# A change to a kernel

A Trainium2 kernel in Tile. Each change is traced through the code before it is run; then its result is given, and at the end why.

## The inputs

From the reference program:

~~~python
kernel_name = 'mk_conv_attn_hybrid_d4_conv_nchw96_39dfa1'
~~~

The reference program's inputs, by name, type and shape:

~~~text
x: float32 [16, 96, 56, 56]
L0_conv_w_pw1: float32 [576, 96]
L0_conv_bn1_g: float32 [576]
L0_conv_bn1_b: float32 [576]
L0_conv_bn1_m: float32 [576]
L0_conv_bn1_v: float32 [576]
L0_conv_w_dw: float32 [576, 1, 3, 3]
L0_conv_bnd_g: float32 [576]
L0_conv_bnd_b: float32 [576]
L0_conv_bnd_m: float32 [576]
L0_conv_bnd_v: float32 [576]
L0_conv_w_pw2: float32 [96, 576]
L0_conv_bn2_g: float32 [96]
L0_conv_bn2_b: float32 [96]
L0_conv_bn2_m: float32 [96]
L0_conv_bn2_v: float32 [96]
L0_conv_w_mask: float32 [1, 96]
L0_conv_b_mask: float32 [1]
L0_conv_w_sal: float32 [576, 96]
L0_conv_b_sal: float32 [576]
L1_conv_norm1_g: float32 [96]
L1_conv_norm1_b: float32 [96]
L1_conv_in_proj_w: float32 [192, 96]
L1_conv_conv_w: float32 [192, 1, 3, 3]
L1_conv_x_proj_w: float32 [4, 8, 192]
L1_conv_dt_projs_w: float32 [4, 192, 6]
L1_conv_dt_projs_b: float32 [4, 192]
L1_conv_A_logs: float32 [768, 1]
L1_conv_Ds: float32 [768]
L1_conv_out_norm_g: float32 [192]
L1_conv_out_norm_b: float32 [192]
L1_conv_out_proj_w: float32 [96, 192]
L1_conv_norm2_g: float32 [96]
L1_conv_norm2_b: float32 [96]
L1_conv_fc1_w: float32 [384, 96]
L1_conv_fc1_b: float32 [384]
L1_conv_fc2_w: float32 [96, 384]
L1_conv_fc2_b: float32 [96]
L2_attn_w1: float32 [192, 96]
L2_attn_bn1_gamma: float32 [192]
L2_attn_bn1_beta: float32 [192]
L2_attn_bn1_mean: float32 [192]
L2_attn_bn1_var: float32 [192]
L2_attn_r: float32 [192, 192]
L2_attn_i: float32 [192, 192]
L2_attn_rb: float32 [192]
L2_attn_ib: float32 [192]
L2_attn_w2: float32 [96, 192]
L2_attn_bn2_gamma: float32 [96]
L2_attn_bn2_beta: float32 [96]
L2_attn_bn2_mean: float32 [96]
L2_attn_bn2_var: float32 [96]
L2_ffn_W1: float32 [384, 96]
L2_ffn_b1: float32 [384]
L2_ffn_W2: float32 [96, 384]
L2_ffn_b2: float32 [96]
L3_attn_w1: float32 [192, 96]
L3_attn_bn1_gamma: float32 [192]
L3_attn_bn1_beta: float32 [192]
L3_attn_bn1_mean: float32 [192]
L3_attn_bn1_var: float32 [192]
L3_attn_r: float32 [192, 192]
L3_attn_i: float32 [192, 192]
L3_attn_rb: float32 [192]
L3_attn_ib: float32 [192]
L3_attn_w2: float32 [96, 192]
L3_attn_bn2_gamma: float32 [96]
L3_attn_bn2_beta: float32 [96]
L3_attn_bn2_mean: float32 [96]
L3_attn_bn2_var: float32 [96]
L3_ffn_W1: float32 [384, 96]
L3_ffn_b1: float32 [384]
L3_ffn_W2: float32 [96, 384]
L3_ffn_b2: float32 [96]
~~~

## The kernel

This version passes the check below. Parts that the changes do not touch are left out, as marked.

~~~python
# ... lines 1 to 3 stand in the diff
import concourse.tile as tile
from concourse import mybir
from concourse.masks import make_identity
F32 = mybir.dt.float32
F16 = mybir.dt.float16
F8 = mybir.dt.float8e5
AF = mybir.ActivationFunctionType
ALU = mybir.AluOpType
AX = mybir.AxisListType
PSUM = bass.MemoryType.PSUM
B, C, S = 16, 96, 56
L = S * S
HID, DIN, MLP, FF = 576, 192, 384, 384
HW = 192
R = 6
P = 128
T = 448
NT = L // T
ROWS = T // S
Q = 112
# ... lines 24 to 32 stand in the diff
    out = np.zeros((n * P,) + v.shape[1:], v.dtype)
    out[: v.shape[0]] = v
    return np.ascontiguousarray(np.moveaxis(out.reshape((n, P) + v.shape[1:]), 0, 1))
def by_scan(a):
    cols = []
    for f, s in ((0, 1), (2, 3)):
        cols += [a[f, :P], a[s, :P], np.concatenate([a[f, P:], a[s, P:]])]
    return np.ascontiguousarray(np.stack(cols, axis=1))
ROW = {0: 0, 2: 6, 1: 64, 3: 70}
ROW_BC = {0: 12, 2: 14, 1: 76, 3: 78}
ROW_ONE = 32
NROW = 80
TILES = [((0, P),), ((1, P),), ((0, 64), (1, 64)), ((2, P),), ((3, P),), ((2, 64), (3, 64))]
def packed(x):
    f = np.float32
    o = {"x": x["x"].reshape(B, C, L)}
    cat = np.concatenate
    def g(layer):
        return lambda name: np.asarray(x[f"{layer}_{name}"])
    w = g("L0_conv")
    o["l0_w1"] = w("w_pw1").T
    o["l0_w2"] = rows128(w("w_pw2").T, 5)
    o["l0_dw"] = rows128(w("w_dw").reshape(HID, 9), 5)
    bn = [w(f"{n}_{v}") for n in ("bn1", "bnd") for v in "gbmv"]
    o["l0_bn"] = np.moveaxis(rows128(np.stack(bn, 1), 5), 2, 1)
    o["l0_bn2"] = np.stack([w(f"bn2_{v}") for v in "gbmv"], 1)
    o["l0_mask"] = np.repeat(w("w_mask").T, C, 1)
    o["l0_bmask"] = np.repeat(w("b_mask")[None], C, 0)
    o["l0_sal"] = cat([w("w_sal").T, w("b_sal")[None]])
    w = g("L1_conv")
    o["l1_n1"] = np.stack([w("norm1_g"), w("norm1_b")], 1)
    o["l1_n2"] = np.stack([w("norm2_g"), w("norm2_b")], 1)
    o["l1_no"] = rows128(np.stack([w("out_norm_g"), w("out_norm_b")], 1), 2)
    o["l1_in"] = w("in_proj_w").T
    cw = w("conv_w").reshape(DIN, 3, 3)
    mixed = cat([cw[P:], cw[P:].transpose(0, 2, 1)])
    o["l1_cw"] = np.stack([cw[:P], mixed], 1).reshape(P, 2, 9)
    xp = w("x_proj_w")
    plain = np.zeros((DIN, 64), f)
    turned = np.zeros((DIN, 64), f)
    for k in range(4):
        to, base = (turned, 64) if k % 2 else (plain, 0)
        to[:, ROW[k] - base : ROW[k] - base + R] = xp[k, :R].T
        to[:, ROW_BC[k] - base : ROW_BC[k] - base + 2] = xp[k, R:].T
    o["l1_xp"] = np.stack([plain[:P], turned[:P]], 1)
    o["l1_xpm"] = cat([plain[P:], turned[P:]])
    wdt = np.zeros((NROW, 6, P), f)
    one = np.zeros((2, NROW, 6, P), f)
    for i, halves in enumerate(TILES):
        at = 0
        for k, n in halves:
            d = slice(0, P) if n == P else slice(P, DIN)
            cols = slice(at, at + n)
            wdt[ROW[k] : ROW[k] + R, i, cols] = w("dt_projs_w")[k, d].T
            wdt[ROW_ONE, i, cols] = w("dt_projs_b")[k, d]
            for j in range(2):
                one[j, ROW_BC[k] + j, i, cols] = 1.0
            at += n
    o["l1_dt"], o["k_b"], o["k_c"] = wdt, one[0], one[1]
    o["k_one"] = np.zeros((NROW, 1), f)
    o["k_one"][ROW_ONE] = 1.0
    o["l1_a"] = by_scan(w("A_logs").reshape(4, DIN))
    o["l1_d"] = rows128(w("Ds").reshape(4, DIN).T, 2)
    o["l1_out"] = rows128(w("out_proj_w").T, 2)
    o["l1_fc1"] = w("fc1_w").T
    o["l1_fc1b"] = rows128(w("fc1_b"), 3)
    o["l1_fc2"] = rows128(w("fc2_w").T, 3)
    o["l1_fc2b"] = w("fc2_b")[:, None]
# ... lines 101 to 132 stand in the diff
    return {k: np.ascontiguousarray(v if v.dtype == f else v.astype(f)) for k, v in o.items()}
class Phase:
    def __init__(self, ctx, tc, src, name):
        self.tc, self.nc, self.src = tc, tc.nc, src
        pool = lambda n, b, **k: ctx.enter_context(tc.tile_pool(name=f"{name}_{n}", bufs=b, **k))
        self.const, self.work, self.pool = pool("c", 1), pool("w", 2), pool
        self.dma_turn = 0
    def c(self, shape, name, dtype=F32):
        return self.const.tile(shape, dtype, tag=name, name=name)
    def dma(self, out, in_):
        self.dma_turn ^= 1
        (self.nc.sync if self.dma_turn else self.nc.gpsimd).dma_start(out, in_)
    def load(self, name):
        a = self.src[name]
        t = self.c(list(a.shape), name)
        self.dma(t, a)
        return t
    def loads(self, *names):
        return [self.load(n) for n in names]
    def folded_bn(self, gbmv, shape, name):
        nc = self.nc
        gm, b, m, v = gbmv
        half = self.c(shape, f"{name}_h")
        nc.vector.memset(half, -0.5)
        s, t = self.c(shape, f"{name}_s"), self.c(shape, f"{name}_t")
        nc.vector.tensor_scalar(t, v, EPS, None, ALU.add)
        nc.gpsimd.tensor_tensor(s, t, half, ALU.pow)
        nc.vector.tensor_tensor(s, s, gm, ALU.mult)
        nc.vector.tensor_tensor(t, m, s, ALU.mult)
        nc.vector.tensor_tensor(t, b, t, ALU.subtract)
        return s, t
    def norm_constants(self):
        nc = self.nc
        self.ident = self.c([P, P], "ident")
        make_identity(nc, self.ident)
        self.ones = self.c([Q, P], "ones")
        nc.vector.memset(self.ones, 1.0)
        self.nhalf = self.c([Q, NQ], "nhalf")
        nc.vector.memset(self.nhalf, -0.5)
    def norm(self, m, parts, outs, ps):
        nc = self.nc
        cm, inv = self.cmat[m], self.inv[m]
        sizes = [p.shape[0] for p in parts]
        cs, sqs = [], []
        for j, n in enumerate(sizes):
            pc = ps.tile([P, 512], F32, tag="ps", name="pc")
            for i, p in enumerate(parts):
                nc.tensor.matmul(
                    pc[:n, :T], cm[: sizes[i], i, P * j : P * j + n], p,
                    start=i == 0, stop=i == len(parts) - 1,
                )
            c = self.work.tile([P, T], F32, tag=f"ln_c{j}", name="ln_c")[:n]
            nc.scalar.copy(c, pc[:n, :T])
            sq = self.work.tile([P, T], F32, tag=f"ln_s{j}", name="ln_s")[:n]
            nc.scalar.activation(sq, pc[:n, :T], AF.Square)
            cs.append(c)
            sqs.append(sq)
        yield
        pv = ps.tile([P, 512], F32, tag="ps", name="pv")
        for q in range(NQ):
            for i, sq in enumerate(sqs):
                nc.tensor.matmul(
                    pv[:Q, q : q + 1], sq[:, Q * q : Q * q + Q], inv[: sizes[i]],
                    start=i == 0, stop=i == len(sqs) - 1,
                )
        v = self.work.tile([Q, NQ], F32, tag="ln_v", name="ln_v")
        nc.vector.tensor_scalar(v, pv[:Q, :NQ], EPS, None, ALU.add)
        r = self.work.tile([Q, NQ], F32, tag="ln_r", name="ln_r")
        nc.gpsimd.tensor_tensor(r, v, self.nhalf, ALU.pow)
        d = self.work.tile([Q, NQ, Q], F32, tag="ln_d", name="ln_d")
        nc.gpsimd.tensor_tensor(
            d,
            self.ident[:Q, :Q].unsqueeze(1).to_broadcast([Q, NQ, Q]),
            r.unsqueeze(2).to_broadcast([Q, NQ, Q]),
            ALU.mult,
        )
        yield
        n = max(sizes)
        pr = ps.tile([P, 512], F32, tag="ps", name="pr")
        nc.tensor.matmul(pr[:n, :T], self.ones[:, :n], d.rearrange("p q t -> p (q t)"), start=True, stop=True)
        for c, out, k in zip(cs, outs or cs, sizes, strict=True):
            narrow = {"saturate": False} if out.dtype == F8 else {}
            nc.vector.tensor_tensor(out, c, pr[:k, :T], ALU.mult, **narrow)
        return outs or cs
def together(*lanes):
    lanes = list(lanes)
    while lanes:
        lanes = [lane for lane in lanes if next(lane, lane) is not lane]
def image(ap):
    return ap.rearrange("c (h w) -> c h w", w=S)
def turned(ap):
    return ap.rearrange("c (h w) -> c w h", w=S)
def depthwise(nc, acc, padded, w):
    out = image(acc)
    for k in range(9):
        view = padded[:, k // 3 : k // 3 + S, k % 3 : k % 3 + S]
        if k == 0:
            nc.vector.tensor_scalar(out, view, w[:, 0:1], None, ALU.mult)
        else:
            nc.vector.scalar_tensor_tensor(out, view, w[:, k : k + 1], out, ALU.mult, ALU.add)
        yield
def padded_images(ph, n):
    tiles = []
    for i in range(n):
        t = ph.c([P, S + 2, S + 2], f"pad{i}")
        ph.nc.gpsimd.memset(t, 0.0)
        tiles.append(t)
    return tiles
def layer0(ctx, tc, src, dst):
    ph = Phase(ctx, tc, src, "l0")
    nc, work = ph.nc, ph.work
    ps = ph.pool("ps", 8, space=PSUM)
    xs, accs, outs = ph.pool("x", 3), ph.pool("acc", 8), ph.pool("o", 3)
    w1, w2, dw, bn, bn2, mask, bmask, sal = ph.loads(
        "l0_w1", "l0_w2", "l0_dw", "l0_bn", "l0_bn2", "l0_mask", "l0_bmask", "l0_sal"
    )
    s1, t1 = ph.folded_bn([bn[:, i] for i in range(4)], [P, 5], "bn1")
    sd, td = ph.folded_bn([bn[:, i] for i in range(4, 8)], [P, 5], "bnd")
    s2, t2 = ph.folded_bn([bn2[:, i : i + 1] for i in range(4)], [C, 1], "bn2")
    nmask = ph.c([C, 1], "nmask")
    nc.vector.tensor_scalar(nmask, bmask, -1.0, None, ALU.mult)
    ident, ones = ph.c([P, P], "ident"), ph.c([P, P], "ones")
    make_identity(nc, ident)
    nc.vector.memset(ones, 1.0)
    pads = padded_images(ph, 3)
    for b in range(B):
        x = xs.tile([C, L], F32, tag="x", name="x")
        nc.sync.dma_start(x, src["x"][b])
        total = work.tile([C, 1], F32, tag="total", name="total")
        nc.vector.tensor_reduce(total, x, AX.X, ALU.add)
        mean = work.tile([C + 1, 1], F32, tag="mean", name="mean")
        nc.vector.memset(mean, 1.0)
        nc.vector.tensor_scalar(mean[:C], total, 1.0 / L, None, ALU.mult)
        wide = work.tile([C + 1, P], F32, tag="wide", name="wide")
        nc.vector.tensor_scalar(wide, ones[: C + 1], mean, None, ALU.mult)
        row = work.tile([P, HID], F32, tag="row", name="row")
        for h in range(2):
            cols = slice(h * HID // 2, (h + 1) * HID // 2)
            p = ps.tile([P, 512], F32, tag="ps", name="p_sal")
            nc.tensor.matmul(p[:, : HID // 2], wide, sal[:, cols], start=True, stop=True)
            nc.scalar.activation(row[:, cols], p[:, : HID // 2], AF.Sigmoid)
        col = work.tile([P, 5], F32, tag="col", name="col")
        above = work.tile([P, 5], F32, tag="above", name="above")
        nc.vector.memset(above, 0.0)
        for j, n in enumerate(SIZES):
            own = work.tile([P, P], F32, tag="own", name="own")
# ... lines 279 to 282 left out
            more = work.tile([P, HID], F32, tag="more", name="more")
# ... lines 284 to 294 left out
        for j, n in enumerate(SIZES):
            pad = pads[(b * len(SIZES) + j) % len(pads)]
            for t in range(NT):
                p = ps.tile([P, 512], F32, tag="ps", name="p1")
                nc.tensor.matmul(p[:n, :T], w1[:, P * j : P * j + n], x[:, T * t : T * t + T], start=True, stop=True)
                nc.scalar.activation(
                    pad[:n, 1 + ROWS * t : 1 + ROWS * t + ROWS, 1 : 1 + S], image(p[:n, :T]), AF.Relu,
                    bias=t1[:n, j : j + 1], scale=s1[:n, j : j + 1],
# ... lines 303 to 307 left out
        for t in range(NT):
            cols = slice(T * t, T * t + T)
            p = ps.tile([P, 512], F32, tag="ps", name="p2")
# ... lines 311 to 314 left out
            pm = ps.tile([P, 512], F32, tag="ps", name="pm")
# ... lines 316 to 320 left out
def layer1(ctx, tc, src, given, dst):
    ph = Phase(ctx, tc, src, "l1")
    nc, work = ph.nc, ph.work
    ps, ps2 = ph.pool("ps", 4, space=PSUM), ph.pool("ps2", 4, space=PSUM)
# ... lines 325 to 329 left out
    ph.cmat = {m: ph.load(f"k_c{m}") for m in (C, DIN)}
    ph.inv = {m: ph.load(f"k_i{m}") for m in (C, DIN)}
    win, n1, n2, no, cw, xp, xpm, wdt, kb, kc, kone, alog, ds, wout, fc1, fc1b, fc2, fc2b = ph.loads(
# ... lines 333 to 336 left out
    p = ps.tile([P, 512], F32, tag="ps", name="p_b")
    nc.tensor.matmul(p[:, 0:1], win[:, :P], n1[:, 1:2], start=True, stop=True)
    for half in range(2):
# ... lines 340 to 343 left out
    p = ps.tile([P, 512], F32, tag="ps", name="p_b")
# ... lines 345 to 348 left out
    p = ps.tile([P, 512], F32, tag="ps", name="p_b")
# ... lines 350 to 361 left out
    def load(b):
        x = xs.tile([C, L], F32, tag="x", name="x")
        nc.sync.dma_start(x, given[b])
        return x
    def front(x, made):
        xn = big(us, C, "xn")
        for t in range(NT):
            cols = slice(T * t, T * t + T)
            yield from ph.norm(C, [x[:, cols]], [xn[:, cols]], ps2)
        for j in range(2):
            for t in range(NT):
                yield
                p = ps2.tile([P, 512], F32, tag="ps", name="p_in")
                if j == 0:
                    nc.tensor.matmul(p[:, :T], win[:, :P], xn[:, T * t : T * t + T], start=True, stop=True)
                else:
                    nc.tensor.matmul(p[:64, :T], win[:, P:], xn[:, T * t : T * t + T], start=True, stop=True)
                    nc.tensor.matmul(
                        p[64:, :T], win[:, P:], turned(xn)[:, ROWS * t : ROWS * t + ROWS], start=True, stop=True
                    )
                nc.scalar.activation(
                    pad[:, 1 + ROWS * t : 1 + ROWS * t + ROWS, 1 : 1 + S], image(p[:, :T]), AF.Identity,
                    bias=b_in[:, j : j + 1],
                )
            u = big(us, P, f"u{j}")
            yield from depthwise(nc, u, pad, cw[:, j])
            nc.scalar.activation(u, u, AF.Silu)
            made.append(u)
# ... lines 390 to 392 left out
        for t in range(NT):
            cols = slice(T * t, T * t + T)
            nc.gpsimd.tensor_copy(image(u0t[:, cols]), turned(u0)[:, ROWS * t : ROWS * t + ROWS])
            yield
            p = ps2.tile([P, 512], F32, tag="ps", name="p_x")
            nc.tensor.matmul(p[:64, :T], xp[:, 0], u0[:, cols], start=True, stop=False)
            nc.tensor.matmul(p[:64, :T], xpm[:64], um[:64, cols], start=False, stop=True)
            nc.tensor.matmul(p[64:NROW, :T], xp[:, 1, : NROW - 64], u0t[:, cols], start=True, stop=False)
            nc.tensor.matmul(p[64:NROW, :T], xpm[64:, : NROW - 64], um[64:, cols], start=False, stop=True)
            nc.scalar.activation(proj[:, cols], p[:NROW, :T], AF.Identity, bias=kone)
    def scanned(u0, um, u0t, proj):
        def steps(group, i):
            pds = []
            e, g = (steep.tile([P, 2, T], F32, tag=n, name=n) for n in ("e", "g"))
            for k, t in enumerate(group):
                pd = ps2.tile([P, 512], F32, tag="ps", name="pd")[:, :T]
                nc.tensor.matmul(pd, wdt[:, i], proj[:, T * t : T * t + T], start=True, stop=True)
                nc.scalar.activation(e[:, k], pd, AF.Abs)
                pds.append(pd)
            n = len(group)
            nc.scalar.activation(e[:, :n], e[:, :n], AF.Exp, scale=-1.0)
            nc.scalar.activation(g[:, :n], e[:, :n], AF.Ln, bias=1.0)
            return pds, e, g
        before = {}
        def scan(group, i, made):
            u, y, add = scans[i]
            back = i >= 3
            for k, t in enumerate(group):
                cols = slice(T * t, T * t + T)
                pd, e, g = made[0][k], made[1][:, k], made[2][:, k]
                one = chunk("one")
                nc.scalar.activation(one, e, AF.Identity, bias=1.0)
                nc.vector.scalar_tensor_tensor(g, one, -1.0, g, ALU.add, ALU.subtract)
                nc.gpsimd.tensor_tensor(e, e, g, ALU.subtract)
                dt = e
                nc.vector.scalar_tensor_tensor(dt, pd, 0.0, e, ALU.max, ALU.add)
                pb, pc = (ps.tile([P, 512], F32, tag="ps", name=n)[:, :T] for n in ("pb", "pcc"))
                for p, w in ((pb, kb), (pc, kc)):
                    nc.tensor.matmul(p, w[:, i], proj[:, cols], start=True, stop=True)
                a = chunk("a")
                nc.scalar.activation(a, dt, AF.Exp, scale=aneg[:, i : i + 1])
                bb = chunk("bb")
                nc.gpsimd.tensor_tensor(bb, dt, u[:, cols], ALU.mult)
                nc.vector.tensor_tensor(bb, bb, pb, ALU.mult)
                h = chunk("h")
                if back:
                    first = before[i][:, 0:1] if i in before else 0.0
                    nc.vector.tensor_tensor_scan(h[:, ::-1], a[:, ::-1], bb[:, ::-1], first, ALU.mult, ALU.add)
                else:
                    first = before[i][:, T - 1 : T] if i in before else 0.0
                    nc.vector.tensor_tensor_scan(h, a, bb, first, ALU.mult, ALU.add)
                before[i] = h
                if add:
                    hc = chunk("hc")
                    nc.vector.tensor_tensor(hc, h, pc, ALU.mult)
                    nc.gpsimd.tensor_tensor(y[:, cols], y[:, cols], hc, ALU.add)
                else:
                    nc.vector.tensor_tensor(y[:, cols], h, pc, ALU.mult)
# ... lines 451 to 453 left out
        for i in (1, 4, 0, 3, 2, 5):
            order = list(range(NT))[:: -1 if i >= 3 else 1]
            units += [(order[k : k + 2], i) for k in range(0, NT, 2)]
        made = steps(*units[0])
        for (group, i), after in zip(units, units[1:] + [None], strict=True):
            ahead = steps(*after) if after else None
            if i == 2 and 2 not in scans:
                nc.vector.scalar_tensor_tensor(y0, u0, dsum[:, 0:1], y0, ALU.mult, ALU.add)
                nc.gpsimd.tensor_tensor(image(y0), image(y0), turned(y0t), ALU.add)
                ym = big(ys, P, "ym")
                scans |= {2: (um, ym, False), 5: (um, ym, True)}
            scan(group, i, made)
            made = ahead
        y1 = ym[:64]
        nc.vector.scalar_tensor_tensor(y1, um[:64], dsum[:64, 1:2], y1, ALU.mult, ALU.add)
        other = big(ys, 64, "other")
        nc.scalar.copy(image(other), turned(ym[64:]))
        nc.gpsimd.tensor_tensor(y1, y1, other, ALU.add)
        return y0, y1
    def back(b, x, y0, y1, chunks, ps):
        for t in chunks:
            cols = slice(T * t, T * t + T)
            yn = yield from ph.norm(DIN, [y0[:, cols], y1[:, cols]], None, ps)
            yield
            p = ps.tile([P, 512], F32, tag="ps", name="p_o")
            for j, n in enumerate((P, 64)):
                nc.tensor.matmul(p[:C, :T], wout[:n, j], yn[j], start=j == 0, stop=j == 1)
            z = work.tile([C, T], F32, tag="z", name="z", bufs=3)
            nc.vector.scalar_tensor_tensor(z, p[:C, :T], b_out, x[:, cols], ALU.add, ALU.add)
            yield
            (zn,) = yield from ph.norm(C, [z], None, ps)
            yield
            hid = work.tile([P, 3, T], F32, tag="hid", name="hid")
            for j in range(3):
                p = ps.tile([P, 512], F32, tag="ps", name="p_f")
                nc.tensor.matmul(p[:, :T], fc1[:, P * j : P * j + P], zn, start=True, stop=True)
                nc.scalar.activation(hid[:, j], p[:, :T], AF.Gelu, bias=b_fc1[:, j : j + 1])
            yield
            p = ps.tile([P, 512], F32, tag="ps", name="p_g")
            for j in range(3):
                nc.tensor.matmul(p[:C, :T], fc2[:, j], hid[:, j], start=j == 0, stop=j == 2)
            nc.vector.scalar_tensor_tensor(z, p[:C, :T], fc2b, z, ALU.add, ALU.add)
            nc.gpsimd.tensor_tensor(z, z, x[:, cols], ALU.add)
            nc.sync.dma_start(dst[b][:, cols], z)
            yield
    x, made = load(0), []
    together(front(x, made))
    for b in range(B):
        later = load(b + 1) if b + 1 < B else None
        y0, y1 = scanned(*made)
        made = []
        together(
            back(b, x, y0, y1, range(0, NT, 2), ps), back(b, x, y0, y1, range(1, NT, 2), ps2),
# ... lines 507 to 667 stand in the diff
    nc = bacc.Bacc("TRN2", target_bir_lowering=False, num_devices=1)
    arrays = {f"in_{k}": v for k, v in packed(inputs).items()}
    src = {k[3:]: nc.dram_tensor(k, v.shape, F32, kind="ExternalInput").ap() for k, v in arrays.items()}
    out = nc.dram_tensor("out", (B, C, L), F32, kind="ExternalOutput").ap()
    between = [nc.dram_tensor(f"x{i}", (B, C, L), F32, kind="Internal").ap() for i in (1, 2)]
    for layer, ends in (
        (layer0, (between[0],)), (layer1, (between[0], between[1])), (layers23, (between[1], out)),
    ):
        with tile.TileContext(nc) as tc, ExitStack() as ctx:
            layer(ctx, tc, src, *ends)
    r = run_bass_kernel_spmd(nc, [arrays], core_ids=[0])
    return r.results[0]["out"].reshape(B, C, S, S)
~~~

## The check

Each version is built for the chip and then run in the instruction-level simulator with its race detector on. The run must end, and the outputs must be finite and agree with the reference within bounds. A version can fail by a data race, a semaphore race, a deadlock, NaN or inf, wrong values, a read of memory that it has not written, or a refusal by the build. The simulator fills memory that was never written with NaN and refuses most reads of bytes that still belong to an earlier tile. Tile gives a tile its slot at its first write; tiles of one tag take their slots in the order in which the code first writes them, while other ready work may be reordered; a deadlock over slots is found when the kernel is built.

## Change 1, to the kernel above

~~~diff
--- before.py
+++ after.py
@@ -1,3 +1,4 @@
+import heapq
 import numpy as np
 from contextlib import ExitStack
 import concourse.bass as bass
@@ -24,9 +25,8 @@
 NQ = T // Q
 EPS = 1e-5
 TOPK = 288
-G = 4
-NG = S // G
-DG = 8
+M = 28
+KH = 32
 SIZES = [128, 128, 128, 128, 64]
 def rows128(v, n):
     v = np.asarray(v)
@@ -101,32 +101,38 @@
     for i, n in enumerate((2, 3)):
         w = g(f"L{n}_attn")
         half = lambda v: np.moveaxis(v.reshape((2, C) + v.shape[1:]), 0, 1)
+        three = lambda v: np.moveaxis(cat([v, v]).reshape((3, P) + v.shape[1:]), 0, 1)
         o[f"a{i}_w1"] = half(w("w1"))
         o[f"a{i}_bn1"] = half(np.stack([w(f"bn1_{v}") for v in ("gamma", "beta", "mean", "var")], 1))
-        turn = [np.diagonal(w("r")), np.diagonal(w("i"))]
-        o[f"a{i}_z"] = np.repeat(np.stack(turn), S, 0)
-        o[f"a{i}_b"] = np.zeros((2 * S, HW), f)
-        o[f"a{i}_b"][0], o[f"a{i}_b"][S] = w("rb"), w("ib")
-        o[f"a{i}_w2"] = half(w("w2").T)
+        turn = [np.diagonal(w("r")), np.diagonal(w("i")), w("rb"), w("ib")]
+        o[f"a{i}_z"] = np.moveaxis(three(np.stack(turn, 1)), 2, 1)
+        o[f"a{i}_w2"] = three(w("w2").T).transpose(2, 1, 0)
         o[f"a{i}_bn2"] = np.stack([w(f"bn2_{v}") for v in ("gamma", "beta", "mean", "var")], 1)
         w = g(f"L{n}_ffn")
         o[f"f{i}_w1"] = w("W1").T
         o[f"f{i}_b1"] = rows128(w("b1"), 3)
         o[f"f{i}_w2"] = rows128(w("W2").T, 3)
-        o[f"f{i}_b2"] = w("b2")[:, None]
+        o[f"f{i}_b2"] = np.repeat(w("b2")[None], Q, 0)
     n = np.arange(S, dtype=np.float64)
     short = 2 * np.pi * np.outer(n, n) / S
-    long = 2 * np.pi / L * n[:, None, None] * (n[None, :, None] + S * n[None, None, :])
     def ahead(t):
         c, s = np.cos(t), np.sin(t)
         return cat([cat([c, -s], -1), cat([s, c], -1)], 0)
     def back(t):
         c, s = np.cos(t), np.sin(t)
         return cat([cat([c, s], -1), cat([-s, c], -1)], 0)
-    o["k_f1"] = ahead(short) / S
-    o["k_f2"] = ahead(long)
+    o["k_f2"] = ahead(short)
     o["k_f3"] = back(short)
-    o["k_f4"] = back(long)[:, :, :S] / S
+    f1, f4 = np.zeros((S, 2, M, 2, 2, KH)), np.zeros((2, 2, KH, M, S, 2))
+    k1 = np.arange(S // 2 + 1)
+    weight = np.where((k1 == 0) | (k1 == S // 2), 0.5, 1.0) / S
+    for j in range(2):
+        for m in range(M):
+            t = 2 * np.pi / L * np.outer(S * n + 28 * j + m, k1)
+            f1[:, j, m, j, 0, : len(k1)], f1[:, j, m, j, 1, : len(k1)] = np.cos(t) / S, -np.sin(t) / S
+            f4[j, 0, : len(k1), m, :, j] = (weight * np.cos(t)).T
+            f4[j, 1, : len(k1), m, :, j] = (-weight * np.sin(t)).T
+    o["k_f1"], o["k_f4"] = f1.reshape(Q, M, P), f4.reshape(P, M, Q)
     for m in (C, DIN):
         o[f"k_c{m}"] = rows128(np.eye(m) - 1.0 / m, -(-m // P))
         o[f"k_i{m}"] = np.full((P, 1), 1.0 / m)
@@ -507,161 +513,307 @@
             *([front(later, made)] if b + 1 < B else []),
         )
         x = later
+def in_order(*tasks):
+    heap, count, now = [], 0, 0.0
+    for t in tasks:
+        heapq.heappush(heap, (0.0, count, t, None))
+        count += 1
+    while heap:
+        ready, _, t, parent = heapq.heappop(heap)
+        now = max(now, ready)
+        got = next(t, None)
+        if got is None:
+            if parent is None:
+                continue
+            parent[1] -= 1
+            if parent[1]:
+                continue
+            t, parent, ready = parent[0], parent[2], now
+        elif isinstance(got, list):
+            up = [t, len(got), parent]
+            for child in got:
+                heapq.heappush(heap, (now, count, child, up))
+                count += 1
+            continue
+        else:
+            now += got[0]
+            ready = now + got[1]
+        heapq.heappush(heap, (ready, count, t, parent))
+        count += 1
 def layers23(ctx, tc, src, given, dst):
     ph = Phase(ctx, tc, src, "l2")
     nc, work = ph.nc, ph.work
-    ps = ph.pool("ps", 2, space=PSUM)
-    pairs = ph.pool("ps2", 3, space=PSUM)
+    pairs = ph.pool("ps2", 4, space=PSUM)
     ts, dram = ph.pool("t", 2), ph.pool("d", 2, space=bass.MemoryType.DRAM)
-    pair = lambda name: pairs.tile([P, 2, 512], F32, tag="ps2", name=name)
-    K2 = 2 * S
-    ph.norm_constants()
-    ph.cmat, ph.inv = {C: ph.load(f"k_c{C}")}, {C: ph.load(f"k_i{C}")}
+    pair = lambda name, cell=P: pairs.tile([P, 1024 // cell, cell], F32, tag="ps2", name=name)
+    ident = ph.c([P, P], "ident")
+    make_identity(nc, ident)
+    nhalf = ph.c([Q, 16], "nhalf")
+    nc.vector.memset(nhalf, -0.5)
     f1, f2, f3, f4 = ph.loads("k_f1", "k_f2", "k_f3", "k_f4")
     weights = []
+    stage, used = work.tile([P, L], F32, tag="x", name="stage", bufs=1), 0
+    def staged(shape, name=None):
+        nonlocal used
+        n = int(np.prod(shape[1:]))
+        a = stage[: shape[0], used : used + n]
+        used += n
+        if len(shape) == 3:
+            a = a.rearrange("p (j n) -> p j n", j=shape[1])
+        if name:
+            ph.dma(a, src[name])
+        return a
     for i in range(2):
-        w = {n: ph.load(f"{n[0]}{i}_{n[1:]}") for n in (
-            "aw1", "abn1", "az", "ab", "aw2", "abn2", "fw1", "fb1", "fw2", "fb2")}
+        w = {n: ph.load(f"{n[0]}{i}_{n[1:]}") for n in ("abn1", "az", "abn2", "fb1")}
+        for n in ("aw1", "aw2", "fw1", "fw2", "fb2"):
+            name = f"{n[0]}{i}_{n[1:]}"
+            w[n] = staged(src[name].shape, name)
         s, t = ph.folded_bn([w["abn1"][:, :, k] for k in range(4)], [C, 2], f"bn1_{i}")
-        wide = ph.c([C, 2, C + 1], f"wide{i}")
+        wide = staged([C, 2, C + 1])
+        mean = ph.c([C, 2], f"wmean{i}")
         first = ph.c([C + 1, HW], f"first{i}")
+        nc.vector.tensor_reduce(mean, w["aw1"], AX.X, ALU.add)
+        nc.vector.tensor_scalar(mean, mean, 1.0 / C, None, ALU.mult)
         for h in range(2):
-            nc.vector.tensor_scalar(wide[:, h, :C], w["aw1"][:, h], s[:, h : h + 1], None, ALU.mult)
+            nc.vector.tensor_scalar(
+                wide[:, h, :C], w["aw1"][:, h], mean[:, h : h + 1], s[:, h : h + 1], ALU.subtract, ALU.mult
+            )
             nc.vector.tensor_copy(wide[:, h, C:], t[:, h : h + 1])
-            p = ps.tile([P, 512], F32, tag="ps", name="p_w")
-            nc.tensor.transpose(p[: C + 1, :C], wide[:, h], ph.ident[:C, :C])
-            nc.vector.tensor_copy(first[:, C * h : C * h + C], p[: C + 1, :C])
+            p = pair("p_w")
+            nc.tensor.transpose(p[: C + 1, 0, :C], wide[:, h], ident[:C, :C])
+            nc.vector.tensor_copy(first[:, C * h : C * h + C], p[: C + 1, 0, :C])
         w["first"] = first
-        nc.vector.tensor_scalar(w["ab"], w["ab"], float(S), None, ALU.mult)
-        w["s2"], w["t2"] = ph.folded_bn([w["abn2"][:, k : k + 1] for k in range(4)], [C, 1], f"bn2_{i}")
+        w["az2"] = ph.c([P, 4, 3], f"az2_{i}")
+        nc.vector.tensor_scalar(w["az2"], w["az"], 2.0, None, ALU.mult)
+        s, t = ph.folded_bn([w["abn2"][:, k : k + 1] for k in range(4)], [C, 1], f"bn2_{i}")
+        nc.vector.tensor_scalar(w["aw2"], w["aw2"], s, None, ALU.mult)
+        w2 = ph.c([P, 3, C], f"w2_{i}")
+        for k in range(3):
+            p = pair("p_w")
+            nc.tensor.transpose(p[:, 0, :C], w["aw2"][:, k], ident[:C, :C])
+            nc.vector.tensor_copy(w2[:, k], p[:, 0, :C])
+        w["w2"] = w2
+        p = pair("p_w")
+        nc.tensor.transpose(p[:1, 0, :C], t, ident[:C, :C])
+        w["impulse"] = ph.c([1, C], f"impulse{i}")
+        nc.vector.tensor_scalar(w["impulse"], p[:1, 0, :C], 2.0 * S, None, ALU.mult)
         for n in ("fw1", "fw2", "fb1", "fb2"):
             q = ph.c(list(w[n].shape), f"{n}q{i}", F8)
             nc.vector.tensor_copy(q, w[n], saturate=False)
-            if n in ("fb1", "fb2"):
+            if n == "fb1":
+                nc.vector.tensor_copy(w[n], q)
+            elif n == "fb2":
+                w[n] = ph.c([Q, C], f"fb2h{i}", F16)
                 nc.vector.tensor_copy(w[n], q)
             else:
                 w[n] = q
         weights.append(w)
-    xns = []
-    for i in range(2):
-        xn = ph.c([C + 1, 2, L], f"xn{i}")
-        nc.gpsimd.memset(xn[C:], 1.0)
-        xns.append(xn)
-    def mixing(t, w, xn):
-        for c in range(NT):
-            cols = slice(T * c, T * c + T)
-            yield from ph.norm(C, [t[:, cols]], [xn[:C, 0, cols]], ps)
-            nc.scalar.copy(xn[:C, 1, cols], xn[:C, 0, cols])
-        flat = xn.rearrange("c two l -> c (two l)")
-        d1 = dram.tile([2, S, S, HW], F32, tag="d1", name="d1")
-        for c in range(S // DG):
-            y = work.tile([K2, DG, HW], F32, tag="y", name="y")
-            for q in range(DG // G):
-                n2 = DG * c + G * q
-                p = pair("p_a").rearrange("p two n -> p (two n)").rearrange("p (g n) -> p g n", g=G)
-                for j in range(G):
-                    tokens = flat[:, n2 + j : n2 + j + S * (K2 - 1) + 1 : S]
-                    nc.tensor.matmul(p[:K2, j, :HW], tokens, w["first"], start=True, stop=True)
-                g = work.tile([K2, G, HW], F32, tag="g", name="g")
+    GROUPS = [[(0, 8), (8, 8)], [(16, 8), (24, 4)]]
+    def stats(t, m0, n):
+        x = t[:, m0 : m0 + n, :C]
+        small = lambda name: work.tile([Q, 16], F32, tag=name, name=name, bufs=3)[:, :n]
+        s1, s2, v, r = small("s1"), small("s2"), small("v"), small("r")
+        sq = work.tile([Q, 16, C], F32, tag="xn", name="sq")[:, :n]
+        nc.scalar.activation(sq, x, AF.Square)
+        nc.vector.tensor_reduce(s1, x, AX.X, ALU.add)
+        nc.vector.tensor_scalar(s1, s1, 1.0 / C, None, ALU.mult)
+        nc.vector.tensor_reduce(s2, sq, AX.X, ALU.add)
+        nc.vector.scalar_tensor_tensor(v, s1, -1.0, s1, ALU.mult, ALU.mult)
+        nc.vector.scalar_tensor_tensor(v, s2, 1.0 / C, v, ALU.mult, ALU.add)
+        nc.vector.tensor_scalar(v, v, EPS, None, ALU.add)
+        nc.gpsimd.tensor_tensor(r, v, nhalf[:, :n], ALU.pow)
+        return s1, v, r
+    def first_half(t, w, d1, half):
+        groups = GROUPS[half]
+        base, n = groups[0][0], sum(g[1] for g in groups)
+        _, v, r = stats(t, base, n)
+        nc.vector.tensor_tensor(t[:, base : base + n, C], v, r, ALU.mult)
+        yield 0.0, 7.0
+        for m0, k in groups:
+            p = pair("p_t")
+            for j in range(k):
+                nc.tensor.transpose(p[: C + 1, j, :Q], t[:, m0 + j], ident[:Q, :Q])
+            xt = work.tile([C + 1, 8, Q], F32, tag="xt", name="xt")
+            nc.scalar.copy(xt[:, :k], p[: C + 1, :k, :Q])
+            yield 0.9, 1.5
+            for at in range(0, k, 4):
+                p = pair("p_a", 256)
+                for j in range(4):
+                    nc.tensor.matmul(p[:Q, j, :HW], xt[:, at + j], w["first"], start=True, stop=True)
+                h = work.tile([Q, 4, HW], F32, tag="h", name="h")
                 nc.vector.scalar_tensor_tensor(
-                    g, p[:K2, :, :HW], 0.0, w["az"].unsqueeze(1).to_broadcast([K2, G, HW]), ALU.max, ALU.mult
+                    h, p[:Q, :, :HW], 0.0,
+                    r[:, m0 - base + at : m0 - base + at + 4].unsqueeze(2).to_broadcast([Q, 4, HW]),
+                    ALU.max, ALU.mult,
                 )
-                if n2 == 0:
-                    nc.vector.tensor_tensor(g[:, 0], g[:, 0], w["ab"], ALU.add)
-                yield
-                p = pair("p_1")
+                yield 1.4, 1.5
+                p = pair("p_1", 256)
+                for j in range(4):
+                    nc.tensor.matmul(p[:, j, :HW], f1[:, m0 + at + j], h[:, j], start=True, stop=True)
+                y = work.tile([P, 4, HW], F32, tag="y", name="y", bufs=3)
+                nc.scalar.copy(y, p[:, :, :HW])
                 for j in range(2):
+                    n2 = M * j + m0 + at
+                    nc.sync.dma_start(d1[:, n2 : n2 + 4], y[64 * j : 64 * j + 64])
+                yield 1.4, 0.0
+    def middle(w, d1, d2):
+        zs = []
+        for half in range(2):
+            z = work.tile([Q, 16, HW], F32, tag="z", name="z")
+            for ri in range(2):
+                at = KH * ri + 16 * half
+                nc.sync.dma_start(z[S * ri : S * ri + S], d1[at : at + 16].rearrange("k n c -> n k c"))
+            zs.append(z)
+        yield 0.0, 8.0
+        rd, idg, rb, ib = (w["az"][:, k] for k in range(4))
+        rd2, rb2 = w["az2"][:, 0], w["az2"][:, 2]
+        for half, z in enumerate(zs):
+            flat = z.rearrange("p k c -> p (k c)")
+            gs = []
+            for k in range(3):
+                col = slice(k, k + 1)
+                p = pair("p_2")
+                for q in range(8):
                     nc.tensor.matmul(
-                        p[:K2, j, : 2 * HW], f1, g[:, 2 * j : 2 * j + 2].rearrange("p g c -> p (g c)"),
-                        start=True, stop=True,
+                        p[:, q, :Q], flat[:, P * (3 * q + k) : P * (3 * q + k) + P], f2, start=True, stop=True
                     )
+                xr, xi = p[:, :, :S], p[:, :, S:Q]
+                tmp = lambda n: work.tile([P, 8, S], F32, tag=n, name=n)
+                a, c, s3, s4 = tmp("na"), tmp("nc"), tmp("n3"), tmp("n4")
+                g = work.tile([P, 8, Q], F32, tag="gg", name="gg", bufs=5)
+                gr, gi = g[:, :, :S], g[:, :, S:]
+                nc.scalar.activation(c, xr, AF.Identity, bias=ib[:, col], scale=idg[:, col])
+                nc.scalar.activation(gr, xi, AF.Abs, scale=idg[:, col])
+                nc.scalar.activation(a, xr, AF.Relu, bias=rb2[:, col], scale=rd2[:, col])
+                nc.vector.scalar_tensor_tensor(s4, xi, rd[:, col], c, ALU.mult, ALU.subtract)
+                nc.vector.scalar_tensor_tensor(s3, xi, rd[:, col], c, ALU.mult, ALU.add)
+                nc.scalar.activation(s4, s4, AF.Relu, scale=-1.0)
+                nc.vector.scalar_tensor_tensor(gr, xr, rd[:, col], gr, ALU.mult, ALU.add)
+                nc.vector.scalar_tensor_tensor(gr, gr, rb[:, col], a, ALU.add, ALU.max)
+                nc.vector.scalar_tensor_tensor(gi, s3, 0.0, s4, ALU.max, ALU.subtract)
+                gs.append(g)
+                yield 1.9, 0.5 if k < 2 else 4.0
+            for at in range(0, 8, 4):
+                p = pair("p_v")
+                for k in range(4):
+                    u, even, odd = at + k, p[:Q, k, :C], p[:Q, 4 + k, :C]
+                    nc.tensor.matmul(even, gs[0][:, u], w["w2"][:, 0], start=True, stop=False)
+                    nc.tensor.matmul(even, gs[1][:64, u], w["w2"][:64, 1], start=False, stop=True)
+                    nc.tensor.matmul(odd, gs[1][64:, u], w["w2"][64:, 1], start=True, stop=False)
+                    nc.tensor.matmul(odd, gs[2][:, u], w["w2"][:, 2], start=False, stop=True)
+                v = work.tile([Q, 8, C], F32, tag="vv", name="vv")
                 nc.scalar.copy(
-                    y[:, G * q : G * q + G].rearrange("p (two g) c -> p two (g c)", two=2), p[:K2, :, : 2 * HW]
+                    v.rearrange("p (u two) c -> p two u c", two=2),
+                    p[:Q, :, :C].rearrange("p (two u) c -> p two u c", two=2),
                 )
-                yield
-            for ri in range(2):
-                nc.sync.dma_start(d1[ri, :, DG * c : DG * c + DG], y[S * ri : S * ri + S])
-        d2 = dram.tile([S, 2, S, HW], F32, tag="d2", name="d2")
-        for c in range(S // DG):
-            z = work.tile([K2, DG, HW], F32, tag="z", name="z", bufs=3)
-            for ri in range(2):
-                nc.sync.dma_start(z[S * ri : S * ri + S], d1[ri, DG * c : DG * c + DG].rearrange("k n c -> n k c"))
-            y = work.tile([K2, DG, HW], F32, tag="y", name="y2")
-            for q in range(DG // G):
-                p = pair("p_2").rearrange("p two n -> p (two n)").rearrange("p (g n) -> p g n", g=G)
-                for j in range(G):
-                    nc.tensor.matmul(p[:K2, j, :HW], f2[:, DG * c + G * q + j], z[:, G * q + j], start=True, stop=True)
-                v = work.tile([K2, G, HW], F32, tag="g", name="v")
-                nc.vector.tensor_scalar(v, p[:K2, :, :HW], 0.0, None, ALU.max)
-                yield
-                p = pair("p_3")
-                for j in range(2):
+                if half == 0 and at == 0:
+                    nc.vector.tensor_tensor(v[:1, 0], v[:1, 0], w["impulse"], ALU.add)
+                yield 3.2, 1.5
+                p = pair("p_u")
+                for k in range(2):
                     nc.tensor.matmul(
-                        p[:K2, j, : 2 * HW], f3, v[:, 2 * j : 2 * j + 2].rearrange("p g c -> p (g c)"),
-                        start=True, stop=True,
+                        p[:Q, 4 * k : 4 * k + 4, :C], f3, v[:, 4 * k : 4 * k + 4], start=True, stop=True
                     )
-                nc.scalar.copy(
-                    y[:, G * q : G * q + G].rearrange("p (two g) c -> p two (g c)", two=2), p[:K2, :, : 2 * HW]
-                )
-                yield
-            for ri in range(2):
-                nc.sync.dma_start(d2[:, ri, DG * c : DG * c + DG], y[S * ri : S * ri + S])
-        for c in range(S // DG):
-            z = work.tile([K2, DG, HW], F32, tag="z", name="z2", bufs=3)
-            for ri in range(2):
-                nc.sync.dma_start(z[S * ri : S * ri + S], d2[DG * c : DG * c + DG, ri].rearrange("n k c -> k n c"))
+                o = work.tile([Q, 8, C], F32, tag="uu", name="uu")
+                nc.scalar.copy(o, p[:Q, :, :C])
+                for ri in range(2):
+                    k1 = KH * ri + 16 * half + 2 * at
+                    nc.sync.dma_start(d2[:, k1 : k1 + 8], o[S * ri : S * ri + S])
+                yield 1.3, 0.0
+    def second_half(t, w, d2, half):
+        groups = GROUPS[half]
+        base, n = groups[0][0], sum(g[1] for g in groups)
+        zs = []
+        for m0, k in groups:
+            z = work.tile([P, 8, C], F32, tag="z4", name="z4", bufs=4)
+            for j in range(2):
+                n2 = M * j + m0
+                nc.sync.dma_start(z[64 * j : 64 * j + 64, :k], d2[n2 : n2 + k].rearrange("n k c -> k n c"))
+            zs.append(z)
+        yield 0.0, 6.0
+        for (m0, k), z in zip(groups, zs):
             p = pair("p_4")
-            for j in range(DG):
-                for h in range(2):
+            for j in range(k):
+                nc.tensor.matmul(p[:Q, j, :C], f4[:, m0 + j], z[:, j], start=True, stop=True)
+            own = t[:, m0 : m0 + k, :C]
+            nc.vector.tensor_tensor(own, own, p[:Q, :k, :C], ALU.add)
+            yield 0.2 * k, 1.0
+        mean, _, r = stats(t, base, n)
+        yield 0.0, 7.0
+        xn = work.tile([Q, 16, C], F32, tag="xn", name="xn")
+        for j in range(n):
+            nc.vector.tensor_scalar(
+                xn[:, j], t[:, base + j, :C], mean[:, j : j + 1], r[:, j : j + 1], ALU.subtract, ALU.mult
+            )
+        yield 0.0, 2.0
+        for m0, k in groups:
+            p = pair("p_t")
+            for j in range(k):
+                nc.tensor.transpose(p[:C, j, :Q], xn[:, m0 - base + j], ident[:Q, :Q])
+            xq = work.tile([C, 2, 4 * Q], F8, tag="xq", name="xq")
+            nc.scalar.copy(xq.rearrange("c b (g q) -> c (b g) q", q=Q)[:, :k], p[:C, :k, :Q], saturate=False)
+            yield 0.9, 1.5
+            y = work.tile([P, 3, 2, 4 * Q], F16, tag="y16", name="y16")
+            for j in range(3):
+                p = pair("p_f", 512)
+                for b in range(k // 4):
                     nc.tensor.matmul(
-                        p[:C, h, S * j : S * j + S], z[:, j, C * h : C * h + C], f4[:, DG * c + j],
-                        start=True, stop=True,
+                        p[:, b, : 4 * Q], w["fw1"][:, P * j : P * j + P], xq[:, b], start=True, stop=True
                     )
-            y = work.tile([C, 2, T], F32, tag="yc", name="yc")
-            nc.vector.tensor_copy(y, p[:C, :, :T])
-            yield
-            p = ps.tile([P, 512], F32, tag="ps", name="p_5")
-            for h in range(2):
-                nc.tensor.matmul(p[:C, :T], w["aw2"][:, h], y[:, h], start=h == 0, stop=h == 1)
-            o = work.tile([C, DG, S], F32, tag="o", name="o")
-            nc.scalar.activation(o, image(p[:C, :T]), AF.Identity, bias=w["t2"], scale=w["s2"])
-            own = turned(t)[:, DG * c : DG * c + DG]
-            nc.gpsimd.tensor_tensor(own, own, o, ALU.add)
-            yield
-    def ffn(t, w):
-        for c in range(NT):
-            cols = slice(T * c, T * c + T)
-            xq = work.tile([C, T], F8, tag="xq", name="xq")
-            yield from ph.norm(C, [t[:, cols]], [xq], ps)
-            yield
-            y = work.tile([P, 3, T], F16, tag="y16", name="y16")
-            for j in range(3):
-                p = ps.tile([P, 512], F32, tag="ps", name="p_f")
-                nc.tensor.matmul(p[:, :T], w["fw1"][:, P * j : P * j + P], xq, start=True, stop=True)
-                nc.scalar.copy(y[:, j], p[:, :T])
-                nc.vector.tensor_scalar(y[:, j], y[:, j], w["fb1"][:, j : j + 1], 0.0, ALU.add, ALU.max)
-            h = work.tile([P, 3, T], F8, tag="h8", name="h8")
-            nc.vector.tensor_copy(h, y, saturate=False)
-            yield
-            p = ps.tile([P, 512], F32, tag="ps", name="p_g")
-            for j in range(3):
-                nc.tensor.matmul(p[:C, :T], w["fw2"][:, j], h[:, j], start=j == 0, stop=j == 2)
-            o = work.tile([C, T], F16, tag="o16", name="o16")
-            nc.scalar.copy(o, p[:C, :T])
-            nc.vector.tensor_scalar(o, o, w["fb2"], None, ALU.add)
-            nc.gpsimd.tensor_tensor(t[:, cols], t[:, cols], o, ALU.add)
-            yield
-    def lane(images, xn, wait):
-        for _ in range(wait):
-            yield
+                own = y[:, j, : k // 4]
+                nc.scalar.copy(own, p[:, : k // 4, : 4 * Q])
+                nc.vector.tensor_scalar(own, own, w["fb1"][:, j : j + 1], 0.0, ALU.add, ALU.max)
+                yield 0.5, 0.3
+            h = work.tile([P, 3, 2, 4 * Q], F8, tag="h8", name="h8")
+            nc.vector.tensor_copy(h[:, :, : k // 4], y[:, :, : k // 4], saturate=False)
+            yield 0.0, 3.0
+            p = pair("p_g")
+            flat = h.rearrange("p j b q -> p j (b q)")
+            for j in range(k):
+                for i in range(3):
+                    nc.tensor.matmul(
+                        p[:Q, j, :C], flat[:, i, Q * j : Q * j + Q], w["fw2"][:, i], start=i == 0, stop=i == 2
+                    )
+            o = work.tile([Q, 8, C], F16, tag="o16", name="o16")[:, :k]
+            nc.scalar.copy(o, p[:Q, :k, :C])
+            nc.vector.tensor_tensor(o, o, w["fb2"].unsqueeze(1).to_broadcast([Q, k, C]), ALU.add)
+            own = t[:, m0 : m0 + k, :C]
+            nc.vector.tensor_tensor(own, own, o, ALU.add)
+            yield 0.2 * k, 2.0
+    def begun(x, t):
+        for m0, k in GROUPS[0] + GROUPS[1]:
+            p = pair("p_x")
+            for j in range(k):
+                nc.tensor.transpose(p[:Q, j, :C], x[:, m0 + j :: M], ident[:C, :C])
+            nc.scalar.copy(t[:, m0 : m0 + k, :C], p[:Q, :k, :C])
+            yield 0.9, 0.5
+    def ended(t, x):
+        for m0, k in GROUPS[0] + GROUPS[1]:
+            p = pair("p_x")
+            for j in range(k):
+                nc.tensor.transpose(p[:C, j, :Q], t[:, m0 + j, :C], ident[:Q, :Q])
+            out = x.rearrange("c (q m) -> c m q", m=M)[:, m0 : m0 + k]
+            nc.scalar.copy(out, p[:C, :k, :Q])
+            yield 0.9, 0.5
+    def lane(images, wait):
+        yield 0.0, wait
         for b in images:
-            t = ts.tile([C, L], F32, tag="t", name="t")
-            nc.sync.dma_start(t, given[b])
-            for w in weights:
-                yield from mixing(t, w, xn)
-                yield from ffn(t, w)
-            nc.sync.dma_start(dst[b], t)
-    together(lane(range(0, B, 2), xns[0], 0), lane(range(1, B, 2), xns[1], 64))
+            x = work.tile([P, L], F32, tag="x", name="x", bufs=1)[:C]
+            nc.sync.dma_start(x, given[b])
+            t = ts.tile([Q, M, C + 1], F32, tag="t", name="t")
+            yield from begun(x, t)
+            for i, w in enumerate(weights):
+                d1 = dram.tile([2 * KH, S, HW], F32, tag="d1", name="d1")
+                d2 = dram.tile([S, 2 * KH, C], F32, tag="d2", name="d2")
+                yield [first_half(t, w, d1, h) for h in range(2)]
+                yield 0.0, 4.0
+                yield from middle(w, d1, d2)
+                yield 0.0, 4.0
+                yield [second_half(t, w, d2, h) for h in range(2)]
+            x = work.tile([P, L], F32, tag="x", name="x", bufs=1)[:C]
+            yield from ended(t, x)
+            nc.sync.dma_start(dst[b], x)
+    in_order(lane(range(0, B, 2), 0.0), lane(range(1, B, 2), 60.0))
 def kernel(**inputs):
     import concourse.bacc as bacc
     from concourse.bass_utils import run_bass_kernel_spmd
~~~

### Trace

1. Hunks in order.
- Hunk 1: imports `heapq`.
- Hunk 2: drops `G`, `NG`, `DG`; adds `M = 28`, `KH = 32`.
- Hunk 3: repacks `a{i}_z` [128,4,3], `a{i}_w2` [96,3,128], `f{i}_b2` [112,96], `k_f1` [112,28,128], `k_f2` [112,112], `k_f4` [128,28,112].
- Hunk 4: adds `in_order`, which only sets trace order. Rewrites `layers23`: PSUM tag `ps2`, 4 slots of 2 banks; `stage` on tag `x` (bufs=1); token-major `t` [112,28,97]; DRAM `d1` [64,56,192], `d2` [56,64,96]; new work tags; `first_half`, `middle`, `second_half`, `begun`, `ended`.

2. Space. PSUM: `pair` is 1024 fp32 per partition, 4 KiB, and 4 slots fill all 8 banks. SBUF per partition, roughly: constants 34 KiB (`f1` 14336 B, `f4` 12544 B), `t` 21.7 KB, `x` 12.5, `xn` 12.3, `xt` 7.2, `h` 6.1, `y` 9.2, `z` 24.6, four `tmp` tags 14.3, `gg` 17.9, `vv`/`uu` 12.3, `z4` 12.3, `y16` 10.8, `h8` 5.4, `xq`/`o16` 4.9. The sum is about 206,000 B, against about 213,000 B usable, roughly 6 KiB of margin. `stage` uses 2 × (192+384+384+288+96+194) = 3076 of 3136 columns, so it fits.

3. Does `stage` get read after tag `x` passes to the first image? `w["aw1"]` and `w["aw2"]` are read only in setup. `fw1`, `fw2` become F8 constants, `fb2` an F16 constant, and `w2`, `first`, `impulse` are constants. All setup reads are traced before `lane`, so the slot frees.

4. Written before read. `t[:, :, C]` is written by `tensor_tensor(t[:, base : base + n, C], v, r, ...)` before the transposes of `t[:, m0 + j]` in the same half. `d1`: `n2 = M * j + m0 + at` runs over m = 0..27 for j = 0, 1, all 56 rows, all 64 k rows. `d2`: `k1 = KH * ri + 16 * half + 2 * at` gives 0, 8, 16, 24 and 32..56, eight wide each, all 64. For the group (24, 4), `xt[:, :k]`, `z[..., :k]`, `xq[:, b]` with b = 0 and `h[:, :, :1]` are read only where written; `flat[:, i, Q*j : Q*j+Q]` ends at 448.

5. Matmul outputs and banks. `p_a`, `p_1`: cells of 256, j = 0, 1 in bank 0 and j = 2, 3 in bank 1, 192 columns each, single matmuls with start and stop. `p_u`: `p[:Q, 4k : 4k+4, :C]` stays in bank k, 384 columns. `p_g`: each j runs its three-matmul group to the end before the next `start`, so clearing the bank's bits harms no open group. `p_f`: bank b, 448 columns.

6. `p_v`: do row tiles collide? `even = p[:Q, k]` lies in bank 0, `odd = p[:Q, 4 + k]` in bank 1. The two 64-row matmuls, `gs[1][:64, u]` (rows 0..63) and `gs[1][64:, u]` (rows 64..127), write different banks, which is the case the Trainium skill, "PSUM — Partial Sum Buffer", forbids only within one bank. Within a bank each 64-row matmul shares rows with its 128-row neighbour. The even group closes before the next even `start`. Channel order: flat column 128·(3q+k) gives k1 = 2q channels 0..127, then 128..191 with k1 = 2q+1 channels 0..63, then 64..191; `three` stacks `cat([v, v])` in the same order.

7. Two engines on one PSUM bank. In `middle`, ScalarE reads `xr`, `xi` and VectorE reads `xi`, `xr` from the same `p_2` tile; Tile serialises same-bank pairs of engines within one tile. Each VectorE instruction takes one PSUM tensor: `s4`, `s3` read `xi` plus SBUF `c`; `gr` reads `xr` plus SBUF `gr`. GpSimd touches only `r`, `v`, `nhalf` in SBUF. The small tiles come from `work.tile(..., name=name, bufs=3)` with an explicit name, so `s1`, `s2`, `v`, `r` are taken as separate tags.

8. Slot cycles. Tag `x`, one slot: `begun` and `ended` span 4 × 1.4 units. Lane 1 starts at 60; a lane 0 image spans several hundred units. Even if two `x` uses interleave in the trace, the second write waits on the first's PE readers in `begun`, or on its ScalarE writers and the store to `dst[b]` in `ended`; the PE work among these needs PSUM slots, which `p_x` tiles of `ended` waiting to be copied into the second `x` may hold. With 4 pair slots and strict alternation, lane B's first `p_x` gets its slot at first write, which cannot happen before its `x` loads, so lane A proceeds only if the tag order permits: tiles of tag `ps2` are first written in code order, so an interleaved B tile ahead of an A tile would block. That needs the two windows to overlap in trace time.

9. How far apart do the lanes run? `now` is one shared clock and advances by every busy term. Busy per image and layer: `first_half` 4×0.9 + 7×2.8 ≈ 23, `middle` 2×(5.7+9) ≈ 29, `second_half` about 5.6+3.6+6+5.6 ≈ 21; 73 per layer, 153 per image with `begun`/`ended`. Lane 1 enters when lane 0 is late in layer 0 `middle`. Sharing the clock, the lanes then stay offset by roughly a third to half of an image, so lane 0's `ended`+`begun` meets lane 1 mid-layer, away from `x`.

10. Long-held tags across lanes. `z` (bufs 2): each `middle` takes both slots. With the offset near one layer's length (73 busy), lane 1's layer 0 `middle` can overlap lane 0's layer 1 `middle`. At now = 60 lane 0 has spent 5.6+7+about 30+12, so it is just entering its first `middle` compute. Lane 1 then runs `begun` and `first_half` (27 busy) while lane 0 runs `middle` (29 busy plus gaps). Lane 1's `z` loads are traced after lane 0's end of `middle`. `gg` has 5 slots, enough for 3 + 2. `r` (bufs 3) is held by two halves of one lane plus one of the other; a fourth `stats` arises when lane 1's `first_half` pair overlaps lane 0's `second_half`, where `r` lives only 7 units to the `xn` loop. With the lanes one phase apart the pairing is lane 0 `second_half` against lane 1 `middle`, then lane 0 `first_half` against lane 1 `second_half`: the fourth `r` waits on a `first_half` whose `h` steps need `ps2` slots, among others; the waiting half traces its next `ps2` tile 9 units later. Tag `xn` (bufs 2) holds `sq` and `xn` similarly. A cycle is possible here but is not shown by hand.

11. Values. Centring folded into `wide`, the bias row scaled by `v*r` = std, and `relu(·)*r` reproduce norm, BN and ReLU. `gr = max(A+|B|, 2·relu(A))`: with B the Abs term this equals relu(A+|B|)+relu(A−|B|) only if zero is covered; `a` ≥ 0 covers it. `gi = relu(s3) − relu(−s4)` is the antisymmetric difference. Factor 2 matches `weight` and `2.0 * S`. Variance as E[x²]−mean² in fp32 is a small drift before F8 rounding. The reference is not printed.

12. Weighing. No certain fault appears. Possible ones, in order: a slot deadlock from the interleaved lanes (step 10), the SBUF margin, then wrong values in the Hermitian algebra. The riskiest new access is the `p_v` pair of half-row matmuls, closed by `odd = p[:Q, 4 + k, :C]`. The forecast is a pass.

Verdict before the run: it passes the check (chance of passing: 57 in 100).

### Result

The version passed the check. It also gave the right result on a Trainium2 chip.

## Why change 1 passed

A near version failed with a data race:

~~~text
PsumBankConflict: PSUM bank conflict (core 0): PE WRITE(p_v_45706) and the earlier PE WRITE(p_v_45706) both use PSUM bank 6, partitions 0-31, and nothing orders them: the earlier instruction is PE instruction #7945 and engine PE is only synchronized with PE instructions through #7932. PSUM collision: two Tensor Engine matmuls from different row tiles (stationary operands at SBUF partitions 0 and 64, tiling mode 64x128) write the same PSUM bank quadrant (partitions 0-111 and 0-111) without ordering. The PE array runs different row tiles of one tiling mode concurrently; on trn2 this is NRT error 1004 (PSUM_COLLISION) at 4 or more fp32 columns per matmul and silently wrong sums at 1-2 columns.
[cut]
~~~

From that version to this one:

~~~diff
--- before.py
+++ after.py
@@ -696,15 +696,15 @@
             for at in range(0, 8, 4):
                 p = pair("p_v")
-                for k in range(8):
-                    u = at + k // 2
-                    out = p[:Q, k, :C]
-                    if k % 2 == 0:
-                        nc.tensor.matmul(out, gs[0][:, u], w["w2"][:, 0], start=True, stop=False)
-                        nc.tensor.matmul(out, gs[1][:64, u], w["w2"][:64, 1], start=False, stop=True)
-                    else:
-                        nc.tensor.matmul(out, gs[1][64:, u], w["w2"][64:, 1], start=True, stop=False)
-                        nc.tensor.matmul(out, gs[2][:, u], w["w2"][:, 2], start=False, stop=True)
+                for k in range(4):
+                    u, even, odd = at + k, p[:Q, k, :C], p[:Q, 4 + k, :C]
+                    nc.tensor.matmul(even, gs[0][:, u], w["w2"][:, 0], start=True, stop=False)
+                    nc.tensor.matmul(even, gs[1][:64, u], w["w2"][:64, 1], start=False, stop=True)
+                    nc.tensor.matmul(odd, gs[1][64:, u], w["w2"][64:, 1], start=True, stop=False)
+                    nc.tensor.matmul(odd, gs[2][:, u], w["w2"][:, 2], start=False, stop=True)
                 v = work.tile([Q, 8, C], F32, tag="vv", name="vv")
-                nc.scalar.copy(v, p[:Q, :, :C])
+                nc.scalar.copy(
+                    v.rearrange("p (u two) c -> p two u c", two=2),
+                    p[:Q, :, :C].rearrange("p (two u) c -> p two u c", two=2),
+                )
                 if half == 0 and at == 0:
                     nc.vector.tensor_tensor(v[:1, 0], v[:1, 0], w["impulse"], ALU.add)
~~~

The weakest place is `p_v` in `middle`. Two 64-row matmuls follow each other there, with stationary operands `gs[1][:64, u]` (partition 0) and `gs[1][64:, u]` (partition 64). The deciding rule is that two TensorE matmuls from different row tiles of one tiling mode may not write the same bank quadrant unordered. The message states it, and so does the Trainium skill, "PSUM — Partial Sum Buffer".

A `pair` has 8 cells of 128 fp32, so cells 0..3 fill the first bank and cells 4..7 the second. The line `u, even, odd = at + k, p[:Q, k, :C], p[:Q, 4 + k, :C]` sends every partition-0 half matmul to the first bank and every partition-64 one to the second. The rearranged `nc.scalar.copy` into `v` restores the interleaved order that the `d2` stores expect.

The near version used `out = p[:Q, k, :C]` for k in 0..7. Cells 0 and 1 share a bank, so `gs[1][:64, u]` at even k and `gs[1][64:, u]` at k + 1 wrote one bank back to back, 96 columns each. These two lines are the only 64-row matmuls that write `p_v`, and they match the message, which names `p_v_45706`, bank 6, stationary partitions 0 and 64, and output partitions 0-111. The message gives error 1004 at 4 or more columns. No chip run of the near version is shown (not run).

The trace in hindsight. Step 6 decided it.

False steps:
- Step 2, "about 206,000 B": 207,542 B unpadded, a margin of about 5,300 B.
- Step 7, "GpSimd touches only `r`, `v`, `nhalf`": it also runs the `ALU.pow` in `folded_bn` and issues `ph.dma` loads.
- Step 9, "153 per image": 2 × 73.4 + 7.2 = 154.
- Step 9, "late in layer 0 `middle`", and step 10, "just entering": compute starts near 50.8, and at 60 the three `p_2` tiles of half 0 are traced, 5.7 of 29.4.

The lane offsets in step 9, "a third to half of an image", and step 10, "near one layer's length (73 busy)", are too large at the entry of lane 1: lane 0 has then done 3.6 + 23.2 + 5.7 = 32.5 busy units, about a fifth of an image. Steps 8 and 10 rested on estimated offsets, step 11 on the unprinted reference. The build settles the slot deadlock and the space; the simulator and chip runs settle the values for these inputs.

To carry over. When a change splits a contraction into 64-row matmuls whose stationary operands start at partitions 0 and 64, work out the PSUM bank and quadrants of each output. Check that the two row tiles never write the same bank quadrant unordered.
